# Feed-forward up projection rotated over four PSUM banks, with the Gram sums moved out of the up loop

A Trainium2 kernel in raw Bass, reviewed for correctness before it was run.

## The reference

~~~python
import numpy as np
import jax
import jax.numpy as jnp
def _softmax(x, axis=-1):
    return jax.nn.softmax(x, axis=axis)
def _gelu(x):
    return jax.nn.gelu(x, approximate=True)
def _silu(x):
    return jax.nn.silu(x)
def _sigmoid(x):
    return jax.nn.sigmoid(x)
def _layernorm(x, axis=-1, eps=1e-05):
    m = jnp.mean(x, axis=axis, keepdims=True)
    v = jnp.var(x, axis=axis, keepdims=True)
    return (x - m) / jnp.sqrt(v + eps)
def _scatter_add(tgt, idx, src, axis=0):
    return tgt.at[idx].add(src)
def _segment_sum(src, seg, n):
    return jax.ops.segment_sum(src, seg, n)
kernel_name = 'mk_vit_tower_d2_tok_img1024_r4_3082a7'
def setup_inputs(seed: int=0):
    np.random.seed(seed)
    _w = jnp.asarray
    def _rec_inputs():
        import jax
        import jax.numpy as jnp
        _rk = jax.random.key(seed)
        x = -0.00016672 + 0.999947 * jax.random.normal(jax.random.fold_in(_rk, 1), (64, 3, 128, 128), jnp.float32)
        return x
    x = _rec_inputs()
    def _L0_tok_setup():
        import jax, jax.numpy as jnp
        import numpy as np
        B, C, H, W_IMG = (64, 3, 96, 96)
        P = 16
        EMBED = 256
        PATCH_DIM = C * P * P
        key = jax.random.key(seed)
        k1, k2 = jax.random.split(key)
        x = jax.random.normal(k1, (B, C, H, W_IMG), dtype=jnp.float32)
        W = jax.random.normal(k2, (PATCH_DIM, EMBED), dtype=jnp.float32) * (1.0 / np.sqrt(PATCH_DIM))
        b = jnp.zeros((EMBED,), dtype=jnp.float32)
        return {'x': x, 'W': W, 'b': b}
    _L0_tok_all = _L0_tok_setup()
    _L0_tok_in = {k: v for k, v in _L0_tok_all.items() if k in ('W', 'b')}
    del _L0_tok_all
    def _L0_attn_setup():
        import jax, jax.numpy as jnp
        import numpy as np
        B, L, E, H = (4, 256, 256, 16)
        D = E // H
        SPARSITY = 0.4
        NEG_INF = jnp.float32(-1e+30)
        key = jax.random.key(seed)
        ks = jax.random.split(key, 8)
        s = 0.02
        return {'hidden_states': jax.random.normal(ks[0], (B, L, E), jnp.float32), 'qkv_w': jax.random.normal(ks[1], (3 * E, E), jnp.float32) * s, 'qkv_b': jax.random.normal(ks[2], (3 * E,), jnp.float32) * s, 'r_w1': jax.random.normal(ks[3], (E // 4, E), jnp.float32) * s, 'r_b1': jax.random.normal(ks[4], (E // 4,), jnp.float32) * s, 'r_w2': jax.random.normal(ks[5], (H, E // 4), jnp.float32) * s, 'r_b2': jax.random.normal(ks[6], (H,), jnp.float32) * s}
    _L0_attn_all = _L0_attn_setup()
    _L0_attn_in = {k: v for k, v in _L0_attn_all.items() if k in ('qkv_w', 'qkv_b', 'r_w1', 'r_b1', 'r_w2', 'r_b2')}
    del _L0_attn_all
    def _L0_ffn_setup():
        import jax, jax.numpy as jnp
        import numpy as np
        E = 8
        G = 4
        LG = 2
        TOPK = 2
        ROUTE_SCALE = 1.0
        def _grouped_mm(x, w, counts):
            counts = counts.astype(jnp.int32)
            if hasattr(jax.lax, 'ragged_dot'):
                return jax.lax.ragged_dot(x, w, counts)
            offs = jnp.cumsum(counts)
            eid = jnp.searchsorted(offs, jnp.arange(x.shape[0]), side='right')
            oh = jax.nn.one_hot(eid, w.shape[0], dtype=x.dtype)
            return jnp.einsum('nd,ne,edh->nh', x, oh, w)
        key = jax.random.key(seed)
        ks = jax.random.split(key, 8)
        bs, slen, dim, hid, shid = (2, 512, 256, 128, 256)
        std = 0.02
        return {'x': jax.random.normal(ks[0], (bs, slen, dim), jnp.float32), 'w_gate': jax.random.normal(ks[1], (E, dim), jnp.float32) * std, 'w1': jax.random.normal(ks[2], (E, dim, hid), jnp.float32) * std, 'w2': jax.random.normal(ks[3], (E, hid, dim), jnp.float32) * std, 'w3': jax.random.normal(ks[4], (E, dim, hid), jnp.float32) * std, 'sw1': jax.random.normal(ks[5], (shid, dim), jnp.float32) * std, 'sw2': jax.random.normal(ks[6], (dim, shid), jnp.float32) * std, 'sw3': jax.random.normal(ks[7], (shid, dim), jnp.float32) * std, 'expert_bias': jnp.zeros((E,), jnp.float32)}
    _L0_ffn_all = _L0_ffn_setup()
    _L0_ffn_in = {k: v for k, v in _L0_ffn_all.items() if k in ('w_gate', 'w1', 'w2', 'w3', 'sw1', 'sw2', 'sw3', 'expert_bias')}
    del _L0_ffn_all
    def _L1_attn_setup():
        import math
        import jax, jax.numpy as jnp
        import numpy as np
        N_HEAD = 16
        X_INT = -100.0
        Y_INT = 1.0
        POWER = 2
        DIVISOR = 1000.0
        def polymax(x):
            m = Y_INT / X_INT
            lin_cond = (x >= X_INT) & (x <= 0)
            x_lin = jnp.where(lin_cond, x, 0.0)
            lin = jnp.where(lin_cond, m * x_lin + Y_INT, 0.0)
            pos_cond = x > 0
            x_pos = jnp.where(pos_cond, x, 0.0)
            poly = jnp.where(pos_cond, x_pos ** POWER + Y_INT, 0.0)
            return (poly + lin) / DIVISOR
        key = jax.random.key(seed)
        k1, k2, k3 = jax.random.split(key, 3)
        B, T, C = (2, 512, 256)
        x = jax.random.normal(k1, (B, T, C), dtype=jnp.float32)
        W_attn = jax.random.normal(k2, (C, 3 * C), dtype=jnp.float32) * (1.0 / math.sqrt(C))
        W_proj = jax.random.normal(k3, (C, C), dtype=jnp.float32) * (1.0 / math.sqrt(C))
        return {'x': x, 'W_attn': W_attn, 'W_proj': W_proj}
    _L1_attn_all = _L1_attn_setup()
    _L1_attn_in = {k: v for k, v in _L1_attn_all.items() if k in ('W_attn', 'W_proj')}
    del _L1_attn_all
    def _L1_ffn_setup():
        import jax, jax.numpy as jnp
        import numpy as np
        EPS = 1e-08
        def _ternary_linear(x, w):
            alpha = jnp.mean(jnp.abs(w))
            w_t = jnp.sign(w) * (jnp.abs(w) > 0.5 * alpha).astype(w.dtype)
            w_q = w + jax.lax.stop_gradient(w_t - w)
            d = x.shape[-1]
            rms = jnp.sqrt(jnp.sum(x * x, axis=-1, keepdims=True)) / jnp.sqrt(jnp.asarray(d, x.dtype))
            x_norm = x / (rms + EPS)
            return jnp.einsum('bsd,fd->bsf', x_norm, w_q)
        key = jax.random.key(seed)
        k1, k2, k3 = jax.random.split(key, 3)
        d_model, d_ff = (256, 1024)
        B, S = (4, 1024)
        x = jax.random.normal(k1, (B, S, d_model), dtype=jnp.float32)
        w_up = jax.random.normal(k2, (d_ff, d_model), dtype=jnp.float32) * 0.02
        w_down = jax.random.normal(k3, (d_model, d_ff), dtype=jnp.float32) * 0.02
        return {'x': x, 'w_up': w_up, 'w_down': w_down}
    _L1_ffn_all = _L1_ffn_setup()
    _L1_ffn_in = {k: v for k, v in _L1_ffn_all.items() if k in ('w_up', 'w_down')}
    del _L1_ffn_all
    return {'x': x, 'L0_tok_W': _L0_tok_in['W'], 'L0_tok_b': _L0_tok_in['b'], 'L0_attn_qkv_w': _L0_attn_in['qkv_w'], 'L0_attn_qkv_b': _L0_attn_in['qkv_b'], 'L0_attn_r_w1': _L0_attn_in['r_w1'], 'L0_attn_r_b1': _L0_attn_in['r_b1'], 'L0_attn_r_w2': _L0_attn_in['r_w2'], 'L0_attn_r_b2': _L0_attn_in['r_b2'], 'L0_ffn_w_gate': _L0_ffn_in['w_gate'], 'L0_ffn_w1': _L0_ffn_in['w1'], 'L0_ffn_w2': _L0_ffn_in['w2'], 'L0_ffn_w3': _L0_ffn_in['w3'], 'L0_ffn_sw1': _L0_ffn_in['sw1'], 'L0_ffn_sw2': _L0_ffn_in['sw2'], 'L0_ffn_sw3': _L0_ffn_in['sw3'], 'L0_ffn_expert_bias': _L0_ffn_in['expert_bias'], 'L1_attn_W_attn': _L1_attn_in['W_attn'], 'L1_attn_W_proj': _L1_attn_in['W_proj'], 'L1_ffn_w_up': _L1_ffn_in['w_up'], 'L1_ffn_w_down': _L1_ffn_in['w_down']}
def reference(x, L0_tok_W, L0_tok_b, L0_attn_qkv_w, L0_attn_qkv_b, L0_attn_r_w1, L0_attn_r_b1, L0_attn_r_w2, L0_attn_r_b2, L0_ffn_w_gate, L0_ffn_w1, L0_ffn_w2, L0_ffn_w3, L0_ffn_sw1, L0_ffn_sw2, L0_ffn_sw3, L0_ffn_expert_bias, L1_attn_W_attn, L1_attn_W_proj, L1_ffn_w_up, L1_ffn_w_down):
    import jax
    import jax.numpy as jnp
    def _L0_tok_ref(x, W, b):
        import jax, jax.numpy as jnp
        import numpy as np
        B, C, H, W_IMG = (64, 3, 96, 96)
        P = 16
        EMBED = 256
        PATCH_DIM = C * P * P
        Bn, Cn, Hn, Wn = x.shape
        gh, gw = (Hn // P, Wn // P)
        patches = x.reshape(Bn, Cn, gh, P, gw, P)
        patches = patches.transpose(0, 2, 4, 1, 3, 5)
        patches = patches.reshape(Bn, gh * gw, Cn * P * P)
        return jnp.einsum('bnd,de->bne', patches, W) + b
    def _L0_attn_ref(hidden_states, qkv_w, qkv_b, r_w1, r_b1, r_w2, r_b2):
        import jax, jax.numpy as jnp
        import numpy as np
        B, L, E, H = (4, 256, 256, 16)
        D = E // H
        SPARSITY = 0.4
        NEG_INF = jnp.float32(-1e+30)
        bsz, tgt_len, embed_dim = hidden_states.shape
        qkv = (hidden_states @ qkv_w.T + qkv_b).reshape(bsz, tgt_len, 3, H, D)
        qkv = jnp.transpose(qkv, (2, 0, 3, 1, 4))
        q, k, v = (qkv[0], qkv[1], qkv[2])
        h1 = jax.nn.relu(hidden_states @ r_w1.T + r_b1)
        routing_logits = jax.nn.sigmoid(h1 @ r_w2.T + r_b2)
        routing_scores = jax.nn.sigmoid(routing_logits)
        attn = jnp.einsum('bhqd,bhkd->bhqk', q, k) / jnp.sqrt(jnp.float32(D))
        k_keep = max(1, int(tgt_len * SPARSITY))
        rs_t = jnp.transpose(routing_scores, (0, 2, 1))
        _, top_idx = jax.lax.top_k(rs_t, k_keep)
        keep = jnp.zeros((bsz, H, tgt_len), dtype=bool)
        keep = keep.at[jnp.arange(bsz)[:, None, None], jnp.arange(H)[None, :, None], top_idx].set(True)
        sparse = jnp.where(keep[:, :, None, :], attn, NEG_INF)
        w = jax.nn.softmax(sparse.astype(jnp.float32), axis=-1).astype(q.dtype)
        out = jnp.einsum('bhqk,bhkd->bhqd', w, v)
        out = jnp.transpose(out, (0, 2, 1, 3)).reshape(bsz, tgt_len, embed_dim)
        return out
    def _L0_ffn_ref(x, w_gate, w1, w2, w3, sw1, sw2, sw3, expert_bias):
        import jax, jax.numpy as jnp
        import numpy as np
        E = 8
        G = 4
        LG = 2
        TOPK = 2
        ROUTE_SCALE = 1.0
        def _grouped_mm(x, w, counts):
            counts = counts.astype(jnp.int32)
            if hasattr(jax.lax, 'ragged_dot'):
                return jax.lax.ragged_dot(x, w, counts)
            offs = jnp.cumsum(counts)
            eid = jnp.searchsorted(offs, jnp.arange(x.shape[0]), side='right')
            oh = jax.nn.one_hot(eid, w.shape[0], dtype=x.dtype)
            return jnp.einsum('nd,ne,edh->nh', x, oh, w)
        bs, slen, dim = x.shape
        xf = x.reshape(-1, dim)
        N = xf.shape[0]
        logits = xf @ w_gate.T
        scores = jax.nn.softmax(logits.astype(jnp.float32), axis=-1)
        original = scores
        s = (scores + expert_bias).reshape(N, G, E // G)
        group_scores = jax.lax.top_k(s, 2)[0].sum(-1)
        top_groups = jax.lax.top_k(group_scores, LG)[1]
        keep = jnp.zeros((N, G), bool).at[jnp.arange(N)[:, None], top_groups].set(True)
        masked = jnp.where(keep[:, :, None], s, -jnp.inf).reshape(N, E)
        topk_idx = jax.lax.top_k(masked, TOPK)[1]
        weights = (jnp.take_along_axis(original, topk_idx, axis=1) * ROUTE_SCALE).astype(x.dtype)
        counts = jnp.bincount(topk_idx.reshape(-1), length=E)
        flat_idx = topk_idx.reshape(-1)
        routed_in = xf[flat_idx]
        routed_in = (routed_in.astype(jnp.float32) * weights.reshape(-1, 1)).astype(x.dtype)
        h = jax.nn.silu(_grouped_mm(routed_in, w1, counts)) * _grouped_mm(routed_in, w3, counts)
        routed_out = _grouped_mm(h, w2, counts)
        shared = jax.nn.silu(xf @ sw1.T) * (xf @ sw3.T) @ sw2.T
        out = shared.at[flat_idx].add(routed_out)
        return out.reshape(bs, slen, dim)
    def _L1_attn_ref(x, W_attn, W_proj):
        import math
        import jax, jax.numpy as jnp
        import numpy as np
        N_HEAD = 16
        X_INT = -100.0
        Y_INT = 1.0
        POWER = 2
        DIVISOR = 1000.0
        def polymax(x):
            m = Y_INT / X_INT
            lin_cond = (x >= X_INT) & (x <= 0)
            x_lin = jnp.where(lin_cond, x, 0.0)
            lin = jnp.where(lin_cond, m * x_lin + Y_INT, 0.0)
            pos_cond = x > 0
            x_pos = jnp.where(pos_cond, x, 0.0)
            poly = jnp.where(pos_cond, x_pos ** POWER + Y_INT, 0.0)
            return (poly + lin) / DIVISOR
        B, T, C = x.shape
        H = N_HEAD
        hd = C // H
        qkv = x @ W_attn
        q, k, v = jnp.split(qkv, 3, axis=-1)
        q = q.reshape(B, T, H, hd).transpose(0, 2, 1, 3)
        k = k.reshape(B, T, H, hd).transpose(0, 2, 1, 3)
        v = v.reshape(B, T, H, hd).transpose(0, 2, 1, 3)
        att = jnp.einsum('bhid,bhjd->bhij', q, k) * (1.0 / math.sqrt(hd))
        causal = jnp.tril(jnp.ones((T, T), dtype=bool))
        att = jnp.where(causal[None, None], att, -jnp.inf)
        att = polymax(att)
        y = jnp.einsum('bhij,bhjd->bhid', att, v)
        y = y.transpose(0, 2, 1, 3).reshape(B, T, C)
        return y @ W_proj
    def _L1_ffn_ref(x, w_up, w_down):
        import jax, jax.numpy as jnp
        import numpy as np
        EPS = 1e-08
        def _ternary_linear(x, w):
            alpha = jnp.mean(jnp.abs(w))
            w_t = jnp.sign(w) * (jnp.abs(w) > 0.5 * alpha).astype(w.dtype)
            w_q = w + jax.lax.stop_gradient(w_t - w)
            d = x.shape[-1]
            rms = jnp.sqrt(jnp.sum(x * x, axis=-1, keepdims=True)) / jnp.sqrt(jnp.asarray(d, x.dtype))
            x_norm = x / (rms + EPS)
            return jnp.einsum('bsd,fd->bsf', x_norm, w_q)
        h = jax.nn.gelu(_ternary_linear(x, w_up), approximate=False)
        return _ternary_linear(h, w_down)
    h = _L0_tok_ref(x, L0_tok_W, L0_tok_b)
    h = h + _L0_attn_ref(_layernorm(h, axis=-1), L0_attn_qkv_w, L0_attn_qkv_b, L0_attn_r_w1, L0_attn_r_b1, L0_attn_r_w2, L0_attn_r_b2)
    h = h + _L0_ffn_ref(_layernorm(h, axis=-1), L0_ffn_w_gate, L0_ffn_w1, L0_ffn_w2, L0_ffn_w3, L0_ffn_sw1, L0_ffn_sw2, L0_ffn_sw3, L0_ffn_expert_bias)
    h = h + _L1_attn_ref(_layernorm(h, axis=-1), L1_attn_W_attn, L1_attn_W_proj)
    h = h + _L1_ffn_ref(_layernorm(h, axis=-1), L1_ffn_w_up, L1_ffn_w_down)
    return h
_drawn_inputs = setup_inputs
def setup_inputs(seed=0):
    import zlib
    import numpy as np
    out = dict(_drawn_inputs(seed))
    spreads = {'L0_tok_b': (0.0, 0.1), 'L0_ffn_expert_bias': (0.0, 0.696)}
    factors = {'L0_attn_qkv_b': 2.693,
     'L0_attn_r_b1': 4.347,
     'L0_ffn_w_gate': 8.0,
     'L0_ffn_w1': 5.468,
     'L0_ffn_w2': 5.026,
     'L0_ffn_w3': 4.73,
     'L0_ffn_sw1': 3.636,
     'L0_ffn_sw2': 3.607,
     'L0_ffn_sw3': 3.601,
     'L1_attn_W_attn': 4.519,
     'L1_attn_W_proj': 4.489}
    for name, (base, spread) in spreads.items():
        noise = np.random.default_rng([zlib.crc32(name.encode()), seed]).standard_normal(out[name].shape)
        drawn = base * np.exp(spread * noise) if base else spread * noise
        out[name] = jnp.asarray(drawn.astype(out[name].dtype))
    for name, factor in factors.items():
        out[name] = (out[name] * factor).astype(out[name].dtype)
    return out
~~~

## The kernel before

This version passed the check below.

Parts that the change does not touch are left out, as marked.

~~~python
from contextlib import ExitStack
import numpy as np
import concourse.bass as bass
from concourse import mybir
ALU = mybir.AluOpType
ACT = mybir.ActivationFunctionType
AX = mybir.AxisListType
F32 = mybir.dt.float32
BF16 = mybir.dt.bfloat16
F16 = mybir.dt.float16
P = 128
SLOTS = 8
IMGS = 8
L = 64
TILES = 4
TOK = IMGS * L
E = 256
C = E // P
NH = 16
HD = E // NH
HP = NH // 2
KEEP = int(L * 0.4)
KP = 6
NX = 8
HID = 128
FF = 1024
NF = FF // P
NEG = -1e30
EPS = 1e-5
VW = HD + 1
BIG = 3e38
WS = 1024.0
HS = 32.0
SETUP_V = 9 + IMGS + 4
TOP = 2 * (KEEP // 8) + 4
TAKEN = -4.0
def build(nc, x, tokW, tokb, wqkv, bqk, bv, rW1, rb1, rW2, rb2, gateW, eb, w1, w3, w2, s1, s3, s2,
          wat, wpr, wup, wdn, ident, par, sel, delta, rev64, cmask, ridx, iota64, rev8, out):
    with ExitStack() as ctx:
        def sb(name, shape, dt=F32):
            return ctx.enter_context(nc.sbuf_tensor(name, shape, dt))
        def sem(name):
            return ctx.enter_context(nc.semaphore(name))
        PS = ctx.enter_context(nc.psum_tensor("PS", [P, 8, 512], F32))
        PF = PS[:, :, :].rearrange("p b n -> p (b n)")
# ... lines 46 to 55 left out
        wat_h = split_weights("wat_h", C, 3 * E); wpr_s = sb("wpr_s", [P, C, E])
        wup_s = sb("wup_s", [P, C, FF]); wdn_s = sb("wdn_s", [P, NF, E])
        ident_s = sb("ident_s", [P, P]); identb = sb("identb", [P, P], BF16); identh = sb("identh", [P, P], F16)
        par_s = sb("par_s", [P, 4])
        late = sb("late", [P, NH * L])
        self_ = late[:, 0:TILES * P].rearrange("p (t m) -> p t m", t=TILES)
        s2_h = late[:, TILES * P:TILES * P + C * E].bitcast(F16).rearrange("p (k c n) -> p k c n", k=2, c=C)
        selb = sb("selb", [P, TILES, P], BF16)
        delta_s = sb("delta_s", [P, NH]); rev64_s = sb("rev64_s", [P, L])
        cmask_s = sb("cmask_s", [P, 4, L]); cmaskb = sb("cmaskb", [P, 4, L], BF16)
        ridx_s = sb("ridx_s", [P, 64]); iota_s = sb("iota_s", [P, 64]); rev8_s = sb("rev8_s", [P, NX])
        ones = sb("ones", [P, P]); mhalf = sb("mhalf", [P, 4]); phalf = sb("phalf", [P, 4])
        H = sb("H", [P, SLOTS * TILES, E])
        work = sb("work", [P, NF, TOK])
        patch = work[:, 0:KP, :]
        st = sb("st", [P, TILES, 6]); mv = sb("mv", [P, TILES, 2])
        st2 = sb("st2", [P, TILES, 6]); mv2 = sb("mv2", [P, TILES, 2])
        ve = sb("ve", [P, TILES]); rstd = sb("rstd", [P, TILES])
        ve2 = sb("ve2", [P, TILES]); rstd2 = sb("rstd2", [P, TILES])
        xn1 = sb("xn1", [P, TILES, E]); xn2 = sb("xn2", [P, TILES, E])
        xT1 = sb("xT1", [P, C, TOK + L]); xT2 = sb("xT2", [P, C, TOK])
        qT = sb("qT", [P, C, TOK]); kM = sb("kM", [P, C, 2, TOK])
        vbuf = sb("vbuf", [P, TILES * HP * 2 * 2 * VW])
        Vb = vbuf[:, :].rearrange("p (j hp e v) -> p j hp e v", j=IMGS, hp=HP, e=2)
        V2 = vbuf[:, 0:TILES * NH * 2 * HD].rearrange("p (t b hp e d) -> p t b hp e d", t=TILES, b=2, hp=HP, e=2)
        h1T = sb("h1T", [64, TOK])
        t1 = sb("t1", [P, L]); sg1 = sb("sg1", [P, L]); t2 = sb("t2", [P, L]); sg2 = sb("sg2", [P, L])
        wk = [sb(f"wk{i}", [P, L]) for i in range(3)]
        m8 = [sb(f"m8_{i}", [P, 8]) for i in range(5)]
        cand = sb("cand", [P, L]); selk = sb("selk", [P, L]); keep = sb("keep", [P, L]); bias = sb("bias", [P, L])
        mb = sb("mb", [P, NH, L], BF16)
        mx = sb("mx", [P, 2, NH])
        Pm = sb("Pm", [P, 2, NH * L]); PT = sb("PT", [P, 2, HP, P])
        rden = sb("rden", [P, NH]); yn = sb("yn", [P, E])
        th = sb("th", [P, C * TOK]); u = sb("u", [P, C * TOK]); hs = sb("hs", [P, C * TOK])
        sabs = sb("sabs", [P, 2]); thr = sb("thr", [P, 2]); nthr = sb("nthr", [P, 2])
        vr = sb("vr", [P, 2, TILES]); rq = sb("rq", [P, 2, TILES]); pq = sb("pq", [P, 2, TILES])
        rr = sb("rr", [P, TILES]); r4 = sb("r4", [P, TILES])
        msq = sb("msq", [P, TILES]); rg = sb("rg", [P, TILES])
        rge = sb("rge", [P, TILES]); rgi = sb("rgi", [P, TILES])
        lg = sb("lg", [P, SLOTS * TILES, NX])
        NT = SLOTS * TILES
        CH = 2 * NT
        RB = CH // 4
        flat = wup_s[:, :, :].rearrange("p c n -> p (c n)")
        rs = {n: flat[:, k * NT * NX:(k + 1) * NT * NX]
              for k, n in enumerate(("ex", "pr", "s", "m", "a", "b", "oh1", "oh2"))}
        r3 = {n: v[:, :].rearrange("p (t e) -> p t e", e=NX) for n, v in rs.items()}
        rsm = {n: sb("rv_" + n, [P, NT]) for n in ("mx", "sum", "inv", "m1", "c1", "m2", "c2")}
        gs, wins, gk, gd = (wdn_s[:, :, :].rearrange("p f n -> p (f n)")[:, k * NT * 4:(k + 1) * NT * 4]
                            .rearrange("p (t g) -> p t g", g=4) for k in range(4))
        cmp = sb("cmp", [P, NT])
        wt = sb("wt", [P, CH]); ei = sb("ei", [P, 2 * NT]); gg = sb("gg", [P, 2 * NT])
        code = sb("code", [P, CH + RB])
        cnt = sb("cnt", [P, NX]); off = sb("off", [P, NX])
        AC = [sb("AT", [P, 64]), sb("CT", [P, 64])]
        tabA = sb("tabA", [64, 2, HID], F16); tabC = sb("tabC", [64, HID])
        one_hot = s1_h[:, :, :, :].rearrange("p k c n -> p (k c n)").rearrange("p (k e) -> p k e", k=RB)
        one_hot_T = w1_s[0:64, :, :, :].rearrange("p e c h -> p (e c h)")[:, NH * L:2 * NH * L].bitcast(F16)
        wz = wup_s[:, :, :].rearrange("p c n -> p (c n)")
        tz = wdn_s[:, :, :].rearrange("p f n -> p (f n)")
        one_hot_w = tz[:, 0:RB * 64].rearrange("p (k e) -> p k e", k=RB)
        wz_k = wz.rearrange("p (k n) -> p k n", k=RB)
        PH = PS[:, 0:2, :].rearrange("p b n -> p (b n)").bitcast(F16)
        racc = sb("racc", [64, HID]); gm = sb("gm", [64, HID]); gT = sb("gT", [P, 64])
        UP_BANKS = (4, 5)
        GRAM_LAG = 3
        spare = work[:, 0:NF, :].rearrange("p (n k) t -> p n (k t)", n=2)
        wup_f = wup_s[:, :, :].rearrange("p c n -> p (c n)")
        wdn_f = wdn_s[:, :, :].rearrange("p f n -> p (f n)")
        half_q = wqkv_h[:, :, :, :].rearrange("p h c n -> p (h c n)")[:, 0:C * FF]
        half_t = tokW_h[:, :, :, :].rearrange("p h k n -> p (h k n)")[:, 0:NF * E]
        wup_t, wdn_t = half_q, half_t
        wup_h = half_q.rearrange("p (c n) -> p c n", c=C)
        wdn_h = half_t.rearrange("p (f n) -> p f n", f=NF)
        w2_f = w2_s[:, :, :].rearrange("p e n -> p (e n)")
        raw, splits, at = [], [], 0
        for area, group in ((w2_f, ((tokW_h, tokW),)), (wup_f, ((wqkv_h, wqkv),)),
                            (wdn_f, ((s1_h, s1), (s3_h, s3), (s2_h, s2), (rW1_h, rW1), (gateW_h, gateW))),
                            (w2_f, ((wat_h, wat),))):
            at = 0
            for dst, src in group:
                n = src.shape[1] * src.shape[2]
                raw.append((area[:, at:at + n].rearrange("p (c n) -> p c n", c=src.shape[1]), src))
                splits.append((raw[-1][0], dst[:, 0, :, :], dst[:, 1, :, :]))
                at += n
        p_hi, p_lo = (w[:, :, :, :].rearrange("p e c h -> p (e c h)")[:, 0:KP * TOK // 2].bitcast(F16)
                      .rearrange("p (k n) -> p k n", k=KP) for w in (w1_s, w3_s))
        x1b = xT1[:, :, :].bitcast(F16)
        x1_hi, x1_lo = x1b[:, :, 0:TOK + L], x1b[:, :, TOK + L:2 * (TOK + L)]
        thb = th[:, :].bitcast(F16).rearrange("p (c k n) -> p c k n", c=C, k=2)
        hs_hi, hs_lo = thb[:, :, 0, :], thb[:, :, 1, :]
        x8 = sb("x8", [P, C, NX])
        kB = kM[:, :, :, :].rearrange("p c e t -> p c (e t)").rearrange("p c (j e q) -> p c j e q", j=IMGS, e=2)
        F = Pm
        relu_s = (th, hs)
        lin = (u, late)
        diag = PT[:, 0, 0:2, :].rearrange("p k n -> p (k n)")
        diag_out = PT[:, 1, :, :].rearrange("p (t k) n -> p t (k n)", t=TILES)
        Gb = work[:, :, :].bitcast(F16)
        G_hi, G_lo = Gb[:, :, 0:TOK], Gb[:, :, TOK:2 * TOK]
        G_both = Gb.rearrange("p f (k n) -> p f k n", k=2)
        x4b = xT2[:, :, :].bitcast(F16)
        x4_hi, x4_lo = x4b[:, :, 0:TOK], x4b[:, :, TOK:2 * TOK]
        g_areas = (w3_s[:, :, :, :].rearrange("p e c h -> p (e c h)"),
                   w1_s[:, :, :, :].rearrange("p e c h -> p (e c h)")[:, 0:2 * TOK],
                   wqkv_h[:, :, :, :].rearrange("p h c n -> p (h c n)")[:, C * FF:C * FF + 2 * TOK].bitcast(F32),
                   tokW_h[:, :, :, :].rearrange("p h k n -> p (h k n)")[:, NF * E:NF * E + 2 * TOK].bitcast(F32))
        g32 = [area[:, k * TOK:(k + 1) * TOK] for area in g_areas for k in range(area.shape[1] // TOK)]
        def sems(names):
            return (sem(n) for n in names.split())
        a_mm, abs_mm, abs_ok, acc_mm, b_mm, bias_ok, Bk_mm = sems("a_mm abs_mm abs_ok acc_mm b_mm bias_ok Bk_mm")
        Bk_out, Bq_mm, Bq_out, Bs_mm, Bv_mm, Bv_out = sems("Bk_out Bq_mm Bq_out Bs_mm Bv_mm Bv_out")
        diag_ok, quad_ok = sems("diag_ok quad_ok")
        cnt_mm, cnt_ok, dn_mm, embed_mm, embed_out, f0_ok = sems("cnt_mm cnt_ok dn_mm embed_mm embed_out f0_ok")
        f2_ok, g_ok, gate_mm, gex_ok, gh_out, gl_ok = sems("f2_ok g_ok gate_mm gex_ok gh_out gl_ok")
        gl_out, gm_ok, gT_mm, gT_ok, h1_mm, h1_out, h2_ok = sems("gl_out gm_ok gT_mm gT_ok h1_mm h1_out h2_ok")
        h3_ok, h4_ok, h5_ok, high_w, hs_ok, hs_split, k_mm = sems("h3_ok h4_ok h5_ok high_w hs_ok hs_split k_mm")
        k_out, keep_ok, lg_ok, lin_ok, loaded_A, loaded_B = sems("k_out keep_ok lg_ok lin_ok loaded_A loaded_B")
        loaded_embed, loaded_experts, loaded_wat, low_w = sems("loaded_embed loaded_experts loaded_wat low_w")
        mb_ok, msq_ok, oh_ok, ohT_mm, ohT_ok, Bk1_out = sems("mb_ok msq_ok oh_ok ohT_mm ohT_ok Bk1_out")
        p_exp, p_hi_ok, p_lo_ok, p_sub, patch_in, pr_mm = sems("p_exp p_hi_ok p_lo_ok p_sub patch_in pr_mm")
        pt_mm, pt_out, pv_mm, q_mm, q_out = sems("pt_mm pt_out pv_mm q_mm q_out")
        r4_step, r8_mm, r8_ok, racc_ok, rden_ok = sems("r4_step r8_mm r8_ok racc_ok rden_ok")
        relu_ok, rg_ok, rg_step, rl_mm, routed_step = sems("relu_ok rg_ok rg_step rl_mm routed_step")
        routed_zero, rsg1, rstd1_ok, rstd2_ok, rstd3_ok = sems("routed_zero rsg1 rstd1_ok rstd2_ok rstd3_ok")
        rstd4_ok, rt1, rt2, s_mm, selk_ok, setup_b = sems("rstd4_ok rt1 rt2 s_mm selk_ok setup_b")
        setup_v, sh_mm, weighted_ok = sems("setup_v sh_mm weighted_ok")
        silu_step, smax, ss_mm, stored = sems("silu_step smax ss_mm stored")
        tab_lo_ok, tab_mm, tab_ok, tab_t, tabT_ok, th_neg = sems("tab_lo_ok tab_mm tab_ok tab_t tabT_ok th_neg")
        th_ok, th_set, thr_ok, top_step, tz_ok, u_ok = sems("th_ok th_set thr_ok top_step tz_ok u_ok")
# ... lines 187 to 193 left out
        def first(g):
            return isinstance(g, int) and g == 0
        def in_reg(eng, value):
            return value if isinstance(value, int) else eng.to_reg(value)
# ... lines 198 to 211 left out
        LAST = SLOTS - 1
# ... lines 213 to 241 left out
        def _(pe):
            PASSES = ((0, 0), (1, 0), (0, 1))
# ... lines 244 to 269 left out
            def two_T(outs_, x, hi_sem, lo_sem, g):
                for c in range(C):
                    for wi, xi in PASSES:
                        if wi == 0:
                            pe.wait_ge((hi_sem, lo_sem)[xi], 2 * g + c + 1)
                        for bank, w, col, done in outs_:
                            m = pe.matmul(PS[:, bank, :], w[:, wi, c, col:col + P], x[xi][:, c, 0:TOK],
                                          start=(c == 0 and wi + xi == 0), stop=(c == C - 1 and xi == 1))
                            if c == C - 1 and xi == 1:
                                m.then_inc(done, 1)
            def A2(g, turn=lambda: None):
# ... lines 281 to 342 left out
            def values(g, t, half):
                pe.wait_ge(pt_out, 2 * (TILES * g + t) + half + 1)
                if t > 1 and half == 0:
                    pe.wait_ge(y_out, TILES * g + t - 1)
                for hp in range(4 * half, 4 * half + 4):
# ... lines 348 to 351 left out
                m.then_inc(pv_mm, 1)
            def attend_first(g, nxt):
                weights_T(g, 0, 0)
                weights_T(g, 0, 1)
# ... lines 356 to 358 left out
                weights_T(g, 1, 1)
                if nxt:
                    pe.wait_ge(pt_out, 2 * (TILES * g + 1) + 1)
                    embed(g + 1, (0,))
                values(g, 1, 0)
                values(g, 1, 1)
                if nxt:
                    embed(g + 1, (1, 2, 3))
                    pe.wait_ge(embed_out, 2 * g + 3)
# ... lines 368 to 460 left out
            def routed_gates(g):
# ... lines 462 to 464 left out
                for k in range(RB):
                    for part in range(2):
                        m = pe.matmul(PS[:, (2, 3, 0, 1)[k // 4], (k % 4) * P:(k % 4 + 1) * P],
                                      one_hot_T[:, k * P:(k + 1) * P], tabA[:, part, :],
                                      start=(part == 0), stop=(part == 1))
                    if k == RB // 2 - 1 or k == RB - 1:
                        m.then_inc(z_mm, 1)
# ... lines 472 to 479 left out
            def B1_qk(g, before):
# ... lines 481 to 483 left out
                    proj_T(4 + c, wat_h, E + c * P, (x1_hi, x1_lo), Bk_mm)
                for c in range(C):
                    if before:
                        pe.wait_ge(h5_ok, TILES * (g - 2) + 2 * c + 2)
                    elif not first(g) and c == 1:
                        pe.wait_ge(h4_ok, 1)
                    proj_T(6 + c, wat_h, c * P, (x1_hi, x1_lo), Bq_mm)
            def B1_v(g, tiles):
                halves_ = (x1_hi, x1_lo)
                for t in tiles:
                    if t == 0:
                        pe.wait_ge(Bq_out, 2 * g + 2)
                    elif t == 2:
                        pe.wait_ge(Bk1_out, 2 * g + 2)
                    for j in (2 * t, 2 * t + 1):
                        for n, ((wi, xi), c) in enumerate((pa, c) for pa in PASSES for c in range(C)):
                            wv = wat_h[:, wi, c, 2 * E:3 * E].rearrange("p (h e d) -> p e h d", e=2, d=HD)
                            for e in range(2):
                                m = pe.matmul(PS[e * L:(e + 1) * L, (7, 5)[t // 2], (j % 4) * P:(j % 4 + 1) * P],
                                              halves_[xi][:, c, j * L:(j + 1) * L], wv[:, e, :, :],
                                              start=(n == 0), stop=(n == 3 * C - 1))
                    m.then_inc(Bv_mm, 1)
            def B2_scores(g, t):
                if t == 0:
                    pe.wait_ge(Bk_out, 2 * g + 2)
                    pe.wait_ge(Bk1_out, 2 * g + 2)
                    pe.wait_ge(Bq_out, 2 * g + 2)
                elif t == 2:
                    pe.wait_ge(lin_ok, TILES * g + 2)
                hb = (t % 2) * 256
                for i in range(4):
                    pe.matmul(PS[:, i, hb:hb + 256], identb[:, :], cmaskb[:, :, :], start=True, stop=False,
                              skip_group_check=True)
                for b in range(2):
                    for c in range(C):
                        for i in range(4):
                            at, r = t * P + b * L, slice(32 * i, 32 * i + 32)
                            m = pe.matmul(PS[:, i, hb + c * P + b * L:hb + c * P + (b + 1) * L],
                                          kB[r, c, 2 * t + b, :, :], qT[r, c, at:at + L],
                                          start=False, stop=True, tile_position=(32 * i, 0), skip_group_check=True)
                m.then_inc(Bs_mm, 1)
            def B2_values(g, pair, bank):
                for t in (2 * pair, 2 * pair + 1):
                    pe.wait_ge(f2_ok, TILES * g + t + 1)
                    for c in range(C):
                        for b in range(2):
                            for i in range(4):
                                at = i * E + c * P + b * L
                                to = c * E + (t % 2) * P + b * L
                                m = pe.matmul(PS[32 * i:32 * i + 32, bank, to:to + L], V2[:, t, b, 2 * i + c, :, :],
                                              F[:, t % 2, at:at + L], start=True, stop=True,
                                              tile_position=(0, 32 * i))
                    m.then_inc(Y_mm, 1)
            def B2_proj(g, pair, bank):
                pe.wait_ge(yT_out, 2 * g + pair + 1)
                for t in (2 * pair, 2 * pair + 1):
                    for c in range(C):
                        m = pe.matmul(PS[:, bank, (t % 2) * E:(t % 2 + 1) * E], xT2[:, c, t * P:(t + 1) * P],
                                      wpr_s[:, c, :], start=(c == 0), stop=(c == C - 1))
                m.then_inc(pr_mm, 1)
            def B3_up(g, nxt):
                pe.wait_ge(x4T_a, 2 * g + 2)
                pe.wait_ge(x4T_v, 2 * g + 2)
                for f in range(NF):
                    if f == 1 and nxt:
                        pe.wait_ge(Bv_out, 4 * g + 8)
                    if f >= 2:
                        pe.wait_ge(g_ok, NF * g + f - 1)
                    for k, (part, c) in enumerate((part, c) for part in (x4_hi, x4_lo) for c in range(C)):
                        m = pe.matmul(PS[:, UP_BANKS[f % 2], :], wup_h[:, c, f * P:(f + 1) * P], part[:, c, :],
                                      start=(k == 0), stop=(k == 2 * C - 1))
                    m.then_inc(up_mm, 1)
                    if f >= GRAM_LAG:
                        gram(g, f - GRAM_LAG)
            def gram(g, f):
                pe.wait_ge(gl_out, NF * g + f + 1)
                for t in range(TILES):
                    m = pe.matmul(PS[:, 6 + t // 2, (t % 2) * E:(t % 2 + 1) * E], G_hi[:, f, t * P:(t + 1) * P],
                                  G_both[:, f, :, t * P:(t + 1) * P], start=(f == 0 and t % 2 == 0),
                                  stop=(f == NF - 1), skip_group_check=True)
                    if f == NF - 1 and t % 2:
                        m.then_inc(ss_mm, 1)
            def B3_down(g, tiles):
                for t in tiles:
                    if t % 2 == 0:
                        pe.wait_ge(msq_ok, TILES * g + t + 2)
                    for k, (part, f) in enumerate((part, f) for part in (G_hi, G_lo) for f in range(NF)):
                        m = pe.matmul(PS[:, 6 + t // 2, (t % 2) * E:(t % 2 + 1) * E],
                                      part[:, f, t * P:(t + 1) * P], wdn_h[:, f, :],
                                      start=(k == 0), stop=(k == 2 * NF - 1))
                    m.then_inc(dn_mm, 1)
            def B3_down_last(g):
                for f in range(NF):
                    pe.wait_ge(gl_out, NF * g + f + 1)
                    if f >= NF - GRAM_LAG:
                        gram(g, f)
                    for t in range(TILES):
                        for part in (G_hi, G_lo):
                            m = pe.matmul(PS[:, t, 0:E], part[:, f, t * P:(t + 1) * P], wdn_h[:, f, :],
                                          start=(f == 0 and part is G_hi), stop=(f == NF - 1 and part is G_lo))
                        if f == NF - 1:
                            m.then_inc(dn_mm, 1)
            def slot_B(g, prev, nxt, routed=None):
                B2_scores(g, 2)
                if not prev:
                    routed_count()
                B2_scores(g, 3)
                if prev:
                    for f in range(NF - GRAM_LAG, NF):
                        gram(g - 1, f)
                    pe.wait_ge(g_ok, NF * g)
                else:
                    pe.wait_ge(Bv_out, 4 * g + 4)
                    pe.wait_ge(tab_ok, 2)
                    pe.wait_ge(tab_lo_ok, 1)
                    pe.wait_ge(racc_ok, 1)
                B2_values(g, 0, 4)
                if prev:
                    B3_down(g - 1, (0, 1))
                B2_proj(g, 0, 5)
                if prev:
                    B3_down(g - 1, (2, 3))
                if nxt:
                    transpose_chunk(g + 1, 0, xn1, 4, xn3_ok, x3T_mm)
                    pe.wait_ge(h4_ok, 2 * g + 1)
                    transpose_chunk(g + 1, 1, xn1, 5, xn3_ok, x3T_mm)
                if routed:
                    routed_sums(g)
                if routed == "batch":
                    routed_turn(g)
                if nxt:
                    B1_qk(g + 1, prev)
                    pe.wait_ge(Bk_out, 2 * g + 4)
                B2_values(g, 1, 4)
                B2_proj(g, 1, 4)
                if routed == "batch":
                    routed_gates(g)
                elif routed:
                    routed_out()
                if nxt:
                    B1_v(g + 1, range(TILES))
                    pe.wait_ge(Bv_out, 4 * g + 6)
                else:
                    pe.wait_ge(h5_ok, TILES * g)
                transpose_in(g, xn2, 6, xn4_ok, x4T_mm)
                if nxt:
                    if routed == "batch":
                        pe.wait_ge(wz_ok, 2 * g)
                    elif routed:
                        pe.wait_ge(r8_ok, 1)
                    B2_scores(g + 1, 0)
                    B2_scores(g + 1, 1)
                B3_up(g, nxt)
            scores(LAST, 1)
            pe.wait_ge(abs_ok, 2)
            pe.wait_ge(h3_ok, 2 * LAST + 1)
            pe.matmul(PS[:, 4, 0:2], ones[:, :], sabs[:, :], start=True, stop=True).then_inc(abs_mm, 1)
            pe.wait_ge(th_set, 2)
            attend_first(LAST, False)
            pe.wait_ge(pt_out, 2 * (TILES * LAST + 2))
            attend_second(LAST, lambda c: transpose_chunk(0, c, xn1, 4 + c, xn3_ok, x3T_mm))
            pe.wait_ge(setup_b, 3)
            pe.wait_ge(low_w, len(splits))
            pe.wait_ge(y_out, TILES * SLOTS)
            B1_qk(0, False)
            turn2(LAST, True)
            A4(LAST, True)
            pe.wait_ge(h3_ok, 2 * SLOTS + 1)
            B1_v(0, range(TILES))
            B2_scores(0, 0)
            B2_scores(0, 1)
            routed_tables()
            slot_B(0, False, True)
            with pe.Fori(1, LAST - 2) as i:
                slot_B(i, True, True, routed="batch")
# ... lines 659 to 663 left out
        def _(act):
# ... lines 665 to 718 left out
            exps(0, 0)
            with act.Fori(0, LAST) as i:
                high_patches(i + 1)
                turns(i, 0)
                exps(i, 1)
                turns(i, 1)
                a_A2(i + 1, lambda: x4_high(i))
                a_A4(i)
                exps(i + 1, 0)
            def routed_tables():
                for n in range(2):
                    act.wait_ge(tab_mm, n + 1)
                    act.activation(AC[n][:, :], PS[:, 4 + 2 * n, 0:64], ACT.Copy).then_inc(tabT_ok, 1)
                for n, dst in enumerate((tabA[:, 0, :], tabC[:, :])):
                    act.wait_ge(tab_t, n + 1)
                    act.activation(dst, PS[0:64, 4 + 2 * n, 0:P], ACT.Copy).then_inc(tab_ok, 1)
            def one_hot_turned(g):
                act.wait_ge(ohT_mm, g)
                act.activation(one_hot_T, PH[0:64, :], ACT.Copy).then_inc(ohT_ok, 1)
            def routed_tanh(g, k):
                cols = slice(k * RB * HID // 2, (k + 1) * RB * HID // 2)
                act.wait_ge(wz_ok, 2 * g - 1 + k)
                act.activation(tz[:, cols], wz[:, cols], ACT.Tanh, scale=0.5).then_inc(tz_ok, 1)
            def a_B1_x(g):
                for c in range(C):
                    act.wait_ge(x3T_mm, 2 * g + c + 1)
                    act.activation(x1_hi[:, c, 0:TOK], PS[:, 4 + c, :], ACT.Copy).then_inc(x3T_a, 1)
            def a_B1_k(g):
                act.wait_ge(Bk_mm, 2 * g + 2)
                for e in range(2):
                    act.activation(kB[:, 1, :, e, :], PS[:, 5, :].rearrange("p (j q) -> p j q", q=L), ACT.Copy,
                                   scale=par_s[:, 2 + e:3 + e]).then_inc(Bk1_out, 1)
            def a_B1_q(g):
                for c in range(C):
                    act.wait_ge(Bq_mm, 2 * g + c + 1)
                    act.activation(qT[:, c, :], PS[:, 6 + c, :], ACT.Copy, scale=1 / WS).then_inc(Bq_out, 1)
            def a_B1_v(g, half):
                act.wait_ge(Bv_mm, TILES * g + 2 * half + 2)
                for e in range(2):
                    r = slice(e * L, (e + 1) * L)
                    act.activation(V2[r, 2 * half:2 * half + 2, :, :, e, :].rearrange("p t b h d -> p (t b) h d"),
                                   PS[r, (7, 5)[half], :].rearrange("p (j h d) -> p j h d", j=4, d=HD),
                                   ACT.Copy, scale=1 / WS).then_inc(Bv_out, 1)
            def relus(g, t):
                hb = (t % 2) * 256
                if not (first(g) and t < 2):
                    act.wait_ge(f2_ok, TILES * g + t - 1)
                act.wait_ge(Bs_mm, TILES * g + 2 * (t // 2) + 2)
                act.activation(relu_s[t % 2][:, :], PS[:, 0:4, hb:hb + 256], ACT.Relu).then_inc(relu_ok, 1)
            def lins(g, t):
                hb = (t % 2) * 256
                act.activation(lin[t % 2][:, :], PS[:, 0:4, hb:hb + 256], ACT.Relu, scale=-0.01).then_inc(lin_ok, 1)
            def quads(g, t):
                act.wait_ge(relu_ok, TILES * g + t + 1)
                v = relu_s[t % 2][:, :]
                act.activation(v, v, ACT.Square).then_inc(quad_ok, 1)
            def a_B3(g, nxt):
                if nxt:
                    relus(g + 1, 0)
                    relus(g + 1, 1)
                for f in range(NF):
                    act.wait_ge(up_mm, NF * g + f + 1)
                    if f == 0 and not first(g):
                        act.wait_ge(gl_out, NF * g)
                    act.activation(g32[f], PS[:, UP_BANKS[f % 2], :], ACT.Gelu).then_inc(g_ok, 1)
                    act.wait_ge(g_ok, NF * g + f + 1)
                    act.activation(G_hi[:, f, :], g32[f], ACT.Copy).then_inc(gh_out, 1)
                    if f < 2 and nxt:
                        quads(g + 1, f)
                        lins(g + 1, f)
            def slot_B(g, prev, nxt, routed=None):
                for t in (2, 3):
                    relus(g, t)
                    quads(g, t)
                    lins(g, t)
                if nxt:
                    a_B1_x(g + 1)
                if routed == "batch":
                    one_hot_turned(g)
                if nxt:
                    a_B1_k(g + 1)
                    a_B1_q(g + 1)
                if routed == "last":
                    act.wait_ge(gT_mm, 1)
                    act.activation(gT[:, :], PS[:, 0, 0:64], ACT.Copy).then_inc(gT_ok, 1)
                if nxt:
                    a_B1_v(g + 1, 0)
                if routed == "batch":
                    routed_tanh(g, 0)
                a_B3_x(g)
                if nxt:
                    a_B1_v(g + 1, 1)
                if routed == "batch":
                    routed_tanh(g, 1)
                a_B3(g, nxt)
            def a_B3_x(g):
                for c in range(C):
                    act.wait_ge(x4T_mm, 2 * g + c + 1)
                    act.activation(x4_hi[:, c, :], PS[:, 6 + c, :], ACT.Copy).then_inc(x4T_a, 1)
            act.wait_ge(loaded_B, 16 * len(loads_B))
            act.wait_ge(embed_mm, TILES * SLOTS)
            act.activation(spare[:, 0, :], wup_f, ACT.Abs, accum_out=sabs[:, 0:1]).then_inc(abs_ok, 1)
            act.activation(spare[:, 1, :], wdn_f, ACT.Abs, accum_out=sabs[:, 1:2]).then_inc(abs_ok, 1)
            turns(LAST, 0)
            exps(LAST, 1)
            turns(LAST, 1)
            a_B1_x(0)
            a_B1_k(0)
            a_B1_q(0)
            x4_high(LAST)
            a_A4(LAST)
            act.wait_ge(gl_ok, 1)
            act.activation(rs["ex"][:, :], rs["a"][:, :], ACT.Exp).then_inc(gex_ok, 1)
            act.wait_ge(V2_zero, 1)
            a_B1_v(0, 0)
            a_B1_v(0, 1)
            relus(0, 0)
            relus(0, 1)
            quads(0, 0)
            lins(0, 0)
            quads(0, 1)
            lins(0, 1)
            routed_tables()
            slot_B(0, False, True)
            with act.Fori(1, LAST - 2) as i:
                slot_B(i, True, True, routed="batch")
            slot_B(LAST - 2, True, True, routed="last")
            slot_B(LAST - 1, True, True)
            slot_B(LAST, True, False)
        @block.gpsimd
        def _(pool):
# ... lines 850 to 880 left out
            def p_rg(g):
                pool.wait_ge(msq_ok, TILES * g + TILES)
                pool.tensor_tensor(rg[:, :], msq[:, :], phalf[:, :], ALU.pow).then_inc(rg_ok, 1)
            def slot_B(g, prev, nxt, routed=None):
                if nxt:
                    p_rstd(ve3_ok, g + 2, ve, rstd, rstd3_ok)
                if prev:
# ... lines 888 to 901 left out
        def _(dve):
# ... lines 903 to 1027 left out
            def soft(g, t):
# ... lines 1029 to 1033 left out
                dve.wait_ge(smax, TILES * g + t + 1)
                if not (first(g) and t < 2):
                    dve.wait_ge(pt_mm, 2 * (TILES * g + t - 1))
                dve.tensor_tensor(Pm[:, t % 2, :].rearrange("p (i h k) -> p i h k", i=4, k=L),
# ... lines 1038 to 1268 left out
            def poly(g, t):
# ... lines 1270 to 1274 left out
                dve.wait_ge(f0_ok, TILES * g + t + 1)
                if not (first(g) and t < 2):
                    dve.wait_ge(Y_mm, TILES * g + t - 1)
                dve.scalar_tensor_tensor(out=F[:, t % 2, :], in0=lin[t % 2][:, :], scalar=1.0,
# ... lines 1279 to 1316 left out
            def g_parts(g, f0, f1):
                for f in range(f0, f1):
                    dve.wait_ge(gh_out, NF * g + f + 1)
                    dve.tensor_tensor(G_lo[:, f, :], g32[f], G_hi[:, f, :], ALU.subtract)\
                       .then_inc(gl_out, 1)
            def mean_squares(g):
# ... lines 1323 to 1340 left out
            def stats3(g):
                stats(g, st, mv, ve, ve3_st, ve3_mv, ve3_ok)
            def slot_B(g, prev, nxt, routed=None):
                if nxt:
                    stats3(g + 1)
                if routed == "batch":
# ... lines 1347 to 1349 left out
                turned(g, 0, 4)
                if nxt:
                    norm3(g + 1)
                poly(g, 2)
# ... lines 1354 to 1357 left out
                stats4(g, 0)
                if nxt:
                    v_x3T(g + 1)
                norm4(g, 0)
# ... lines 1362 to 1365 left out
                if routed == "last":
                    gated_sums()
                if nxt:
                    v_B1(g + 1)
                turned(g, 1, 4)
# ... lines 1371 to 1383 left out
                g_parts(g, 0, 2)
                if nxt:
                    poly(g + 1, 0)
                g_parts(g, 2, 4)
                if nxt:
                    poly(g + 1, 1)
                g_parts(g, 4, NF)
            setup_B()
            attend(LAST, 0)
# ... lines 1393 to 1428 left out
def _layout(inputs):
# ... lines 1430 to 1460 left out
    maps = dict(
        x=x, tokW=chunks(a["L0_tok_W"]), tokb=rows(a["L0_tok_b"]), wqkv=chunks(qkv), bqk=bqk, bv=rows(qb[2 * E:]),
        rW1=chunks(a["L0_attn_r_w1"].T), rb1=a["L0_attn_r_b1"][:, None], rW2=a["L0_attn_r_w2"].T,
        rb2=np.tile(a["L0_attn_r_b2"], IMGS)[:, None], gateW=chunks(a["L0_ffn_w_gate"].T),
# ... lines 1465 to 1471 left out
def kernel(**inputs):
# ... lines 1473 to 1476 left out
    args = {n: nc.dram_tensor("in_" + n, v.shape, F32, kind="ExternalInput").ap() for n, v in arrays.items()}
    out = nc.dram_tensor("out_0", (SLOTS, P, TILES, E), F32, kind="ExternalOutput").ap()
# ... lines 1479 to 1483 left out
~~~

## The change

The change lets the tensor engine run further ahead of the Gelu evacuation in the last feed-forward block. The up projection now cycles through banks 4, 6, 7 and 5 instead of two banks, so a chunk waits for the Gelu four chunks back rather than two. Banks 6 and 7 used to hold the Gram accumulation during that loop, so `GRAM_LAG = NF` moves all Gram matmuls after it. They now run at the start of the next slot, or inside the final down projection, and the `g_ok` wait in `slot_B` moves ahead of them.

~~~diff
--- before.py
+++ after.py
@@ -117,10 +117,10 @@
         one_hot_w = tz[:, 0:RB * 64].rearrange("p (k e) -> p k e", k=RB)
         wz_k = wz.rearrange("p (k n) -> p k n", k=RB)
         PH = PS[:, 0:2, :].rearrange("p b n -> p (b n)").bitcast(F16)
         racc = sb("racc", [64, HID]); gm = sb("gm", [64, HID]); gT = sb("gT", [P, 64])
-        UP_BANKS = (4, 5)
-        GRAM_LAG = 3
+        UP_BANKS = (4, 6, 7, 5)
+        GRAM_LAG = NF
         spare = work[:, 0:NF, :].rearrange("p (n k) t -> p n (k t)", n=2)
         wup_f = wup_s[:, :, :].rearrange("p c n -> p (c n)")
         wdn_f = wdn_s[:, :, :].rearrange("p f n -> p (f n)")
         half_q = wqkv_h[:, :, :, :].rearrange("p h c n -> p (h c n)")[:, 0:C * FF]
@@ -544,14 +544,14 @@
             def B3_up(g, nxt):
                 pe.wait_ge(x4T_a, 2 * g + 2)
                 pe.wait_ge(x4T_v, 2 * g + 2)
                 for f in range(NF):
-                    if f == 1 and nxt:
+                    if f == 3 and nxt:
                         pe.wait_ge(Bv_out, 4 * g + 8)
-                    if f >= 2:
-                        pe.wait_ge(g_ok, NF * g + f - 1)
+                    if f >= 4:
+                        pe.wait_ge(g_ok, NF * g + f - 3)
                     for k, (part, c) in enumerate((part, c) for part in (x4_hi, x4_lo) for c in range(C)):
-                        m = pe.matmul(PS[:, UP_BANKS[f % 2], :], wup_h[:, c, f * P:(f + 1) * P], part[:, c, :],
+                        m = pe.matmul(PS[:, UP_BANKS[f % 4], :], wup_h[:, c, f * P:(f + 1) * P], part[:, c, :],
                                       start=(k == 0), stop=(k == 2 * C - 1))
                     m.then_inc(up_mm, 1)
                     if f >= GRAM_LAG:
                         gram(g, f - GRAM_LAG)
@@ -588,11 +588,11 @@
                 if not prev:
                     routed_count()
                 B2_scores(g, 3)
                 if prev:
+                    pe.wait_ge(g_ok, NF * g)
                     for f in range(NF - GRAM_LAG, NF):
                         gram(g - 1, f)
-                    pe.wait_ge(g_ok, NF * g)
                 else:
                     pe.wait_ge(Bv_out, 4 * g + 4)
                     pe.wait_ge(tab_ok, 2)
                     pe.wait_ge(tab_lo_ok, 1)
@@ -779,9 +779,9 @@
                 for f in range(NF):
                     act.wait_ge(up_mm, NF * g + f + 1)
                     if f == 0 and not first(g):
                         act.wait_ge(gl_out, NF * g)
-                    act.activation(g32[f], PS[:, UP_BANKS[f % 2], :], ACT.Gelu).then_inc(g_ok, 1)
+                    act.activation(g32[f], PS[:, UP_BANKS[f % 4], :], ACT.Gelu).then_inc(g_ok, 1)
                     act.wait_ge(g_ok, NF * g + f + 1)
                     act.activation(G_hi[:, f, :], g32[f], ACT.Copy).then_inc(gh_out, 1)
                     if f < 2 and nxt:
                         quads(g + 1, f)
~~~

## The check

The check is the build for the chip, then a run in the instruction-level simulator with its race detector on. The run must end, and the outputs must be finite and agree with the reference within bounds. The ways it can end:

A. it passes
B. a data race: two accesses to the same memory (SBUF, PSUM or DRAM) that nothing orders, a PSUM bank conflict among them
C. a semaphore race: a wait that different increments can meet, or an increment or clear that is not ordered with a wait and can change what the wait sees
D. deadlock or hang: instructions wait on each other for ever, whether the build finds the cycle, the simulator stops, or the run times out
E. NaN or inf turns up in an output or on the way
F. wrong values: finite, but they differ from the reference by more than the check allows
G. a read of memory that was never written or still holds another tile's data, or an access out of bounds
H. the build refuses the kernel: no space, an operand or instruction that the hardware rules do not allow, or a check of the builder such as low-precision accumulation
I. the chip stops the program with an error

## The review, before the run

**Rotation inside `B3_up`.** Chunk f writes `UP_BANKS[f % 4]`, and from f = 4 on it waits for `g_ok >= NF*g + f - 3`. For f = 4 that is NF*g+1, so the Gelu of chunk 0 in bank 4 has finished. For f = 7 it is NF*g+4, so chunk 3 in bank 5 has finished. PE and ACT use the same index. Each `g32[f]` is a separate area, so the deeper run-ahead overwrites no SBUF. Safe.

**First use of each bank in a slot.**
- Bank 4 keeps its old ordering for f = 0.
- Banks 6 and 7 hold the x4 transposes. The `x4T_a` and `x4T_v` waits at 2g+2 cover both readers.
- Bank 7 also held `B1_v` tiles 0 and 1. `pe.wait_ge(Bv_out, 4 * g + 6)` precedes the transposes.
- Bank 5 is first used at f = 3, and the `Bv_out >= 4*g + 8` wait moved there. ACT adds four per slot, so slot g+1 ends at 4g+8. Correct.

**Ordinary slot boundary.** Chunks 4 to 7 are still in banks 4, 6, 7 and 5 when `B3_up` ends. The next `slot_B` writes only banks 0 to 3 in `B2_scores`. It then waits for `g_ok >= NF*g`, meaning all Gelus of slot g-1, before `gram(g - 1, f)` writes banks 6 and 7. `B2_values` into bank 4 comes later. Safe.

**Gram accumulation.** f = 0 comes first, and in `slot_B` the Gram matmuls are one unbroken run. `start` at even t clears the bank's bits, and odd t overwrites where they are clear. `ss_mm` still counts two per slot.

**Deadlock.** `gram(g-1, 7)` needs `gl_out` = NF*g, which DVE reaches at the end of its own slot g-1. That needs only `gh_out` from ACT and the polys for scores 0 and 1. No cycle found. G is overwritten only after the next slot's `up_mm`, and PE issues those matmuls after the Gram and down reads.

**Last slot: `B3_down_last`.** This place deserves the least trust. There is no following `slot_B`, so the moved `g_ok` wait never covers `g = LAST`. The function is unchanged in text, but its condition `if f >= NF - GRAM_LAG` was f >= 5 and is now f >= 0. `gram(LAST, 0)` therefore runs at once, after only `pe.wait_ge(gl_out, NF * g + f + 1)` with f = 0. That value proves that the Gelu, copy and subtraction of chunk 0 are done, and nothing about later chunks.

`gram(LAST, 0)` writes all of bank 6 (t = 0, 1) and bank 7 (t = 2, 3). Bank 6 then holds up chunk 5 and bank 7 holds chunk 6. Their readers are ACT's `act.activation(g32[f], PS[:, UP_BANKS[f % 4], :], ACT.Gelu)` for f = 5 and 6, which raise `g_ok` to NF*LAST+6 and +7. The highest `g_ok` value PE has waited for is NF*LAST+4, at f = 7. Neither wait orders the Gram write after those reads.

The window is real. After Gelu 3, ACT must still do copy 3, Gelu 4 and copy 4 before it reads bank 6. PE has only four matmuls of chunk 7 left, and `gl_out` for chunk 0 was reached long before. The Gram write can land before or during the read. Gelu 5 and 6 would then take Gram sums as input, so values would be wrong as well. The Trainium skill's "PSUM — Partial Sum Buffer" page also makes a TensorE write and a ScalarE access to one bank and quadrant at the same time a collision error.

In the old version the up chunks used banks 4 and 5 and Gram owned 6 and 7, so this function needed no `g_ok` wait. The omitted PE lines after the loop have room only for the three remaining `slot_B` calls, `B3_down_last` and the next block's decorator. A hidden wait there is unlikely.

The down matmuls into banks 0 to 3 are unaffected. Shapes and dtypes are unchanged.

A 4%, B 89%, C 1%, D 2%, E 0.5%, F 2.5%, G 0.5%, H 0.3%, I 0.2%

Forecast: B

## The result

The version failed with a data race.

~~~text
PsumBankConflict: PSUM bank conflict (core 0): Activation READ(PS) and the earlier PE WRITE(PS) both use PSUM bank 6, partitions 0-31, and nothing orders them: the earlier instruction is PE instruction #7322 and engine Activation is only synchronized with PE instructions through #7301. Two engines may not access one 2048-byte PSUM bank within the same 32-partition quadrant at the same time, reads included and whether or not their bytes overlap (here partitions 0-127 on PE and 0-127 on Activation): the bank is one single-ported RAM per partition and the hardware does not arbitrate. On trn2 the NEFF runs to completion and NRT reports TRAINIUM_NC_ERROR_TYPE_PSUM_COLLISION (NRT_EXEC_COMPLETED_WITH_ERR, code 1004), a colliding read can return corrupted data and a colliding Activation or DVE write is mostly dropped; measured for every pairing of a PE write, an Activation read or write and a DVE read or write in one block, clean across quadrants and across banks. Order the two with a semaphore wait, or put them on different banks. (neuron-cc's scheduler fences such pairs, in a pass concourse does not run; Tile serializes the accesses to each PSUM bank.)
Prior Instruction I-3709 :  PE Matmult wait:S[gl_out]>=58 out=[dt.float32@PS_set+3072:[[4096, 128], [1, 256]]] in=[dt.float16@work_set+1024:[[8192, 128], [512, 2], [1, 128]], dt.float16@work_set+1024:[[8192, 128], [1, 128]]] start_tensor_calc=False stop_tensor_calc=False tile_size=(128, 128) tile_position=(0, 0) 
Current Instruction I-4445 : ACT Activation wait:S[up_mm]>=62 out=[dt.float32@w1_s_set+512:[[2048, 128], [1, 512]]] in=[dt.float32@PS_set+3072:[[4096, 128], [1, 512]], 0, 1, 0] func=ActivationFunctionType.Gelu  update:S[g_ok]++1
~~~

## The repair

A later version passed the same check. Against the failing version:

~~~diff
--- before.py
+++ after.py
@@ -570,18 +570,19 @@
                     for k, (part, f) in enumerate((part, f) for part in (G_hi, G_lo) for f in range(NF)):
                         m = pe.matmul(PS[:, 6 + t // 2, (t % 2) * E:(t % 2 + 1) * E],
                                       part[:, f, t * P:(t + 1) * P], wdn_h[:, f, :],
                                       start=(k == 0), stop=(k == 2 * NF - 1))
                     m.then_inc(dn_mm, 1)
             def B3_down_last(g):
                 for f in range(NF):
                     pe.wait_ge(gl_out, NF * g + f + 1)
                     if f >= NF - GRAM_LAG:
+                        pe.wait_ge(g_ok, NF * g + NF)
                         gram(g, f)
                     for t in range(TILES):
                         for part in (G_hi, G_lo):
                             m = pe.matmul(PS[:, t, 0:E], part[:, f, t * P:(t + 1) * P], wdn_h[:, f, :],
                                           start=(f == 0 and part is G_hi), stop=(f == NF - 1 and part is G_lo))
                         if f == NF - 1:
                             m.then_inc(dn_mm, 1)
             def slot_B(g, prev, nxt, routed=None):
                 B2_scores(g, 2)
~~~

## Why

The cause is in the last slot. `UP_BANKS = (4, 6, 7, 5)` puts up-projection results into banks 6 and 7, which the Gram sums also use. `GRAM_LAG = NF` makes the test `if f >= NF - GRAM_LAG` in `B3_down_last` true from f = 0. Nothing between `B3_up(LAST, ...)` and the first `gram(LAST, ...)` waits for the Gelus that read those two banks.

The numbers in the message identify both instructions, with NF = 8 and LAST = 7.

- **The write.** It waits for `S[gl_out]>=58`. The code waits for `NF * g + f + 1`, so 56 + f + 1 = 58 gives f = 1. The output offset 3072 is 6 × 512, the start of bank 6, with 256 columns. This is `gram(LAST, 1)` at t = 0. The operand offset 1024 in `work` is `G_hi` chunk 1, which agrees.
- **The read.** It waits for `S[up_mm]>=62`, so 56 + f + 1 = 62 gives f = 5. `UP_BANKS[5 % 4]` is bank 6. This is the Gelu of chunk 5.

The instruction numbers fit as well. `up_mm` at 62 is raised by the last matmul of chunk 5, which fits #7301. After it come:

- 8 matmuls for chunks 6 and 7
- 4 for `gram(LAST, 0)`
- 8 down matmuls for f = 0
- then the first matmul of `gram(LAST, 1)`

That is 7301 + 8 + 4 + 8 + 1 = 7322, if each matmul takes one number. It leaves no room for a further matmul in between, though a wait carried by a matmul, as in the message, would take no number of its own.

What PE has waited for about this slot's Gelus is weaker. Its highest `g_ok` wait is `NF * g + f - 3` at f = 7, which is 60, the Gelu of chunk 3. The `gl_out` values 57 and 58 concern chunks 0 and 1. The Gelu of chunk 5 raises `g_ok` to 62, and PE waits for nothing that implies it before this write.

By the same reasoning `gram(LAST, 0)` writes bank 6 unordered, and bank 7 has the same gap against the Gelu of chunk 6. The message names only one pair. The named write is called the earlier one, so in that run Gram matmuls had reached bank 6 before the Gelu of chunk 5 read it. The t = 0 and t = 1 matmuls of `gram(LAST, 0)` fill all 512 columns, so in that order the up result is overwritten as well as contended for.

Earlier slots do not show this. `slot_B` was changed to run `pe.wait_ge(g_ok, NF * g)` before `gram(g - 1, f)`, which covers every Gelu of slot g-1. `LAST` has no following `slot_B`.

The repair is one line, `pe.wait_ge(g_ok, NF * g + NF)` before `gram(g, f)`. At f = 0 it waits for 64, so all eight Gelus of the slot have finished before the first Gram write. That covers bank 6 (62) and bank 7 (63). It is a real ordering edge from reader to overwriter, so it cures the fault rather than hiding it. On later trips of f the wait is already met.

It cannot deadlock on `B3_down_last`, because the Gelus need only up matmuls issued earlier on PE and earlier work. The repaired version passed.

The wait is stronger than the two banks require. Since it sits ahead of the down matmuls of f = 0, it also holds those back. A narrower wait of `NF * g + 7` would order both banks; not run. The result shows no comparison of the failing version's outputs with the reference.

## On a chip

Yes: the Trainium skill's "PSUM — Partial Sum Buffer" page and the tool message both say that a TensorE write and a ScalarE read of one bank and quadrant at the same time raise a collision error (status 1004), and that the read can return wrong data. Even without simultaneous access, a Gram write that lands first replaces up chunk 5 or 6 before its Gelu reads it, which rests on the code; how often the timing would do so on a chip was not run.

## The review in hindsight

The review was right in letter, place and mechanism. The deciding step was to follow the moved wait to the one slot that has no successor: "There is no following `slot_B`, so the moved `g_ok` wait never covers `g = LAST`."

It then re-evaluated an unchanged line under the new constant, from f >= 5 to f >= 0, and compared the highest `g_ok` PE had waited for (NF*LAST+4) with the values needed (+6 and +7). The tool's numbers, f = 5 in bank 6 against a Gram write in `B3_down_last`, match that.

The review named `gram(LAST, 0)` where the message names `gram(LAST, 1)`. Both are unordered with the Gelu of chunk 5, so this is a difference in which pair was reported and not an error. Its inference that the omitted lines hold no extra wait is supported by the message's "nothing orders them"; the instruction count from #7301 to #7322 would not show a wait that a matmul carries.

## What to carry to other kernels

When a PSUM bank gains a second use, list every place that writes it, and for each find the wait that covers the last reader of the other use. Pay particular attention to the final trip or epilogue, where a wait moved into the next trip's prologue does not exist. When a constant such as a lag changes, evaluate every condition that uses it again, even where the text is unchanged. A wait on a later-stage semaphore for chunk 0 proves nothing about the readers of chunks 5 and 6.
